# Reworked start-up pipeline: batch element 0's second T product and its two reads move into the slot schedule, with double-buffered gnorm and ssum

A Trainium2 kernel in raw Bass, reviewed for correctness before it was run.

## The reference

~~~python
import numpy as np
import jax
import jax.numpy as jnp
def _softmax(x, axis=-1):
    return jax.nn.softmax(x, axis=axis)
def _gelu(x):
    return jax.nn.gelu(x, approximate=True)
def _silu(x):
    return jax.nn.silu(x)
def _sigmoid(x):
    return jax.nn.sigmoid(x)
def _layernorm(x, axis=-1, eps=1e-05):
    m = jnp.mean(x, axis=axis, keepdims=True)
    v = jnp.var(x, axis=axis, keepdims=True)
    return (x - m) / jnp.sqrt(v + eps)
def _scatter_add(tgt, idx, src, axis=0):
    return tgt.at[idx].add(src)
def _segment_sum(src, seg, n):
    return jax.ops.segment_sum(src, seg, n)
kernel_name = 'mk_conv_preact_d1_conv_nhwc16_r2_6c1e6b'
def setup_inputs(seed: int=0):
    np.random.seed(seed)
    _w = jnp.asarray
    def _rec_inputs():
        import jax
        import jax.numpy as jnp
        _gk = jax.random.key(seed)
        x = -0.0002928 + 1 * jax.random.normal(jax.random.fold_in(_gk, 1), (8, 256, 32, 16), jnp.float32)
        return x
    x = _rec_inputs()
    def _L0_conv_setup():
        import jax, jax.numpy as jnp
        import numpy as np
        B, S, C_IN, M = (8, 256, 32, 16)
        C_OUT, N_HEADS = (32, 8)
        C_H = C_OUT * N_HEADS
        def _mv_linear(x, W, b):
            return jnp.einsum('oc,bscm->bsom', W, x) + b[None, None, :, None]
        key = jax.random.key(seed)
        ks = jax.random.split(key, 9)
        scale = 0.02
        return {'x': jax.random.normal(ks[0], (B, S, C_IN, M), dtype=jnp.float32), 'Wq': jax.random.normal(ks[1], (C_H, C_IN), dtype=jnp.float32) * scale, 'bq': jnp.zeros((C_H,), dtype=jnp.float32), 'Wk': jax.random.normal(ks[2], (C_H, C_IN), dtype=jnp.float32) * scale, 'bk': jnp.zeros((C_H,), dtype=jnp.float32), 'Wv': jax.random.normal(ks[3], (C_H, C_IN), dtype=jnp.float32) * scale, 'bv': jnp.zeros((C_H,), dtype=jnp.float32), 'Wo': jax.random.normal(ks[4], (C_OUT, C_H), dtype=jnp.float32) * scale, 'bo': jnp.zeros((C_OUT,), dtype=jnp.float32)}
    _L0_conv_all = _L0_conv_setup()
    _L0_conv_in = {k: v for k, v in _L0_conv_all.items() if k in ('Wq', 'bq', 'Wk', 'bk', 'Wv', 'bv', 'Wo', 'bo')}
    del _L0_conv_all
    return {'x': x, 'L0_conv_Wq': _L0_conv_in['Wq'], 'L0_conv_bq': _L0_conv_in['bq'], 'L0_conv_Wk': _L0_conv_in['Wk'], 'L0_conv_bk': _L0_conv_in['bk'], 'L0_conv_Wv': _L0_conv_in['Wv'], 'L0_conv_bv': _L0_conv_in['bv'], 'L0_conv_Wo': _L0_conv_in['Wo'], 'L0_conv_bo': _L0_conv_in['bo']}
def reference(x, L0_conv_Wq, L0_conv_bq, L0_conv_Wk, L0_conv_bk, L0_conv_Wv, L0_conv_bv, L0_conv_Wo, L0_conv_bo):
    import jax
    import jax.numpy as jnp
    def _L0_conv_ref(x, Wq, bq, Wk, bk, Wv, bv, Wo, bo):
        import jax, jax.numpy as jnp
        import numpy as np
        B, S, C_IN, M = (8, 256, 32, 16)
        C_OUT, N_HEADS = (32, 8)
        C_H = C_OUT * N_HEADS
        def _mv_linear(x, W, b):
            return jnp.einsum('oc,bscm->bsom', W, x) + b[None, None, :, None]
        Q = _mv_linear(x, Wq, bq)
        K = _mv_linear(x, Wk, bk)
        V = _mv_linear(x, Wv, bv)
        Vp = jnp.transpose(V, (0, 3, 1, 2))
        Kt = jnp.transpose(K, (0, 3, 1, 2))
        Qp = jnp.transpose(Q, (0, 3, 2, 1))
        QK = Qp @ Kt
        A = jax.nn.softmax(QK, axis=-1)
        out = jnp.einsum('bmcC,bmsC->bsCm', A, Vp)
        return _mv_linear(out, Wo, bo)
    def _gn(v, G=8, eps=1e-05):
        B_, H_, W_, C_ = v.shape
        g = v.reshape(B_, H_, W_, G, C_ // G)
        m = jnp.mean(g, axis=(1, 2, 4), keepdims=True)
        s = jnp.var(g, axis=(1, 2, 4), keepdims=True)
        return ((g - m) / jnp.sqrt(s + eps)).reshape(v.shape)
    def _ln_c(v, eps=1e-06):
        m = jnp.mean(v, axis=-1, keepdims=True)
        s = jnp.var(v, axis=-1, keepdims=True)
        return (v - m) / jnp.sqrt(s + eps)
    def _ln_t(v, eps=1e-05):
        m = jnp.mean(v, axis=-1, keepdims=True)
        s = jnp.var(v, axis=-1, keepdims=True)
        return (v - m) / jnp.sqrt(s + eps)
    def _to_tokens(v):
        B_, H_, W_, C_ = v.shape
        return v.reshape(B_, H_ * W_, C_)
    def _from_tokens(t, like):
        return t.reshape(like.shape)
    x = x + _L0_conv_ref(_gn(x), L0_conv_Wq, L0_conv_bq, L0_conv_Wk, L0_conv_bk, L0_conv_Wv, L0_conv_bv, L0_conv_Wo, L0_conv_bo)
    return x
_drawn_inputs = setup_inputs
def setup_inputs(seed=0):
    import zlib
    import numpy as np
    out = dict(_drawn_inputs(seed))
    spreads = {'L0_conv_bq': (0.0, 0.388),
     'L0_conv_bk': (0.0, 0.338),
     'L0_conv_bv': (0.0, 0.1),
     'L0_conv_bo': (0.0, 0.1)}
    factors = {'L0_conv_Wq': 8.0, 'L0_conv_Wk': 3.111}
    for name, (base, spread) in spreads.items():
        noise = np.random.default_rng([zlib.crc32(name.encode()), seed]).standard_normal(out[name].shape)
        drawn = base * np.exp(spread * noise) if base else spread * noise
        out[name] = jnp.asarray(drawn.astype(out[name].dtype))
    for name, factor in factors.items():
        out[name] = (out[name] * factor).astype(out[name].dtype)
    return out
~~~

## The kernel before

This version passed the check below.

Parts that the change does not touch are left out, as marked.

~~~python
import numpy as np
from contextlib import ExitStack
import concourse.bass as bass
from concourse import mybir
B, S, C, M = 8, 256, 32, 16
CH = 256
G = 8
P = 128
Q = P // C
T = M // Q
SC = S // P
HC = CH // P
PER_GROUP = S * C * (M // G)
EPS = 1e-5
NP = 3
ST = NP * (C + 1)
DIAG = 0
SAME = DIAG + C
MEAN = SAME + P
PICK = MEAN + 2 * P
ONES = PICK + M
LOMASK = ONES + C
OWN = LOMASK + 1
PAIR = OWN + Q
BLO = PAIR + 2
TLO = BLO + 1
PICKT = TLO + 1
NCONST = PICKT + T
ANCHOR = {1: 1, 2: 12, 3: 24, 4: 37, **{j: M * (j - 2) + 3 for j in range(5, B)}}
CHAIN = dict(
    sum_rows=-19, mean=-16, gram=-11, variance=-6, t01_product=0, tb_product=3, t23_product=4,
    sum_groups=-18, read_mean=-15, read_gram=-9, sum_diagonal=-8, read_variance=-5,
    read_t0=1, read_t1=2, read_tb=4, read_t2=5, read_t3=6,
)
NEVER = -1000
HI_FIRST, SPLIT_WQ = 6, 9
EARLY = {
    1: {**CHAIN, **dict(sum_rows=NEVER, mean=NEVER, gram=NEVER, sum_groups=NEVER, read_mean=NEVER, read_gram=NEVER,
                        sum_diagonal=NEVER, variance=-1, read_variance=-1, t23_product=2, tb_product=1,
                        read_t0=0, read_t1=1, read_tb=2, read_t2=3, read_t3=4)},
    2: {**CHAIN, **dict(sum_rows=-11, mean=-9, gram=-7, variance=-4, sum_groups=-11, read_mean=-9,
                        read_gram=-6, sum_diagonal=-5, read_variance=-4)},
    3: {**CHAIN, **dict(sum_rows=-14, mean=-12, gram=-10, sum_groups=-13, read_mean=-11)},
    4: {**CHAIN, **dict(sum_rows=-17, mean=-14, sum_groups=-16, read_mean=-13)},
    5: {**CHAIN, **dict(sum_rows=-18, sum_groups=-17)},
}
OUT = dict(read_acc=3, a_columns=4, read_a=6, weights=12, read_weights=14,
           y01_product=11, read_y01=12, y23_product=15)
OUT_LAST = dict(read_acc=3, a_columns=4, read_a=5, weights=8, read_weights=10,
                y01_product=1, read_y01=3, y23_product=2, read_y23=4,
                y01_second=12, read_y01_second=13, y23_second=13, read_y23_second=14)
def due(step, slot):
    for j, anchor in ANCHOR.items():
        if slot == anchor + EARLY.get(j, CHAIN)[step]:
            return j
    return None
def shape_constants():
    p = np.arange(P)
    k = np.zeros((P, NCONST), np.float32)
    k[p, DIAG + p % C] = 1.0
    k[:, SAME:SAME + P] = (p[:, None] // (2 * C) == p[None, :] // (2 * C)) / PER_GROUP
    for hf in range(2):
        rows = (p // C) % 2 == hf
        k[rows, MEAN + hf * P:MEAN + (hf + 1) * P] = -1.0 / (PER_GROUP * C)
    for m in range(M):
        k[C * (m % Q) + m // Q, PICK + m] = 1.0
# ... lines 67 to 78 left out
def build(nc, x_rows, x_cols, wq_stack, wq_rep, bq_rep, wk_rep, bk_rep, wv, wo, bv, bo_rep, consts, y_cols):
    f32 = mybir.dt.float32
    f32r = mybir.dt.float32r
    ALU = mybir.AluOpType
    ACT = mybir.ActivationFunctionType
    AX = mybir.AxisListType
    NS = 4
    NE = 2 * Q
    LEAD = 2
    AHEAD = 3
    ctx = ExitStack()
    with ctx:
        def sb(name, shape, dt=f32):
            return ctx.enter_context(nc.sbuf_tensor(name, shape, dt))
        def bank(name):
            return ctx.enter_context(nc.psum_tensor(name, [P, 512], f32))
        def sem(name):
            return ctx.enter_context(nc.semaphore(name))
# ... lines 97 to 105 left out
        bq_rows = sb("bq_rows", [P, T, CH], f32r)
        bk_sb = sb("bk_sb", [P, CH])
        wv_sb = sb("wv_sb", [P, HC, C])
        wo_sb = sb("wo_sb", [P, HC, C])
# ... lines 110 to 113 left out
        half = sb("half", [P, T])
        xs = sb("xs", [P, B, SC, M, C])
        xT = sb("xT", [P, B, T, S])
        xc = sb("xc", [P, SC, M, C + 1])
        xcT = sb("xcT", [P, 2, T, S])
        part = sb("part", [P, G // 2])
        nm = sb("nm", [P, G])
        nm_own = sb("nm_own", [P, T, 2])
        nmT = sb("nmT", [P, B, T])
        gram = sb("gram", [P, T, C + 1])
        gdiag = sb("gdiag", [P, T, C])
        trace = sb("trace", [P, T])
        vare = sb("vare", [P, T])
        rs2 = sb("rs2", [P, T])
        rs = sb("rs", [P, B, T])
        gnorm = sb("gnorm", [P, T, C])
        ssum = sb("ssum", [P, T])
        sblk = sb("sblk", [P, 2, Q, T])
        sblk_first = sb("sblk_first", [P, Q, C // T, T])
        tb_rows = sb("tb_rows", [P, CH])
        tb_hi = sb("tb_hi", [P, CH], f32r)
        tb_st = sb("tb_st", [P, CH], f32r)
        t_sb = sb("t_sb", [P, 2, T + 1, CH])
        t_parts = sb("t_parts", [P, 2, 2, T + 1, CH], f32r)
        stack = sb("stack", [ST, 2, Q, T, CH], f32r)
        negmax = sb("negmax", [P, NS, HC])
        rowsum = sb("rowsum", [P, NE // Q, Q, HC])
        e_sb = sb("e_sb", [P, NE, HC, CH])
        recip = sb("recip", [P, T, Q, HC, C])
        a_sb = sb("a_sb", [P, CH])
        aT = sb("aT", [P, HC, M])
        ws = sb("ws", [P, HC, T, Q, C])
# ... lines 146 to 218 left out
        def stat_bank(j):
            return acc if j == 1 else bx
        def t23_bank(j):
            return {0: bx}.get(j, bz)
        def y23_bank(j):
# ... lines 224 to 232 left out
        def _(sp):
# ... lines 234 to 237 left out
            def stack_up(j):
# ... lines 239 to 248 left out
                def bias(part):
                    dst = stack[NP * C:NP * C + 2, side] if part == 0 else stack[NP * C + 2:ST, side]
                    src = t_parts[0:2 * M, side, 0, T, :] if part == 0 else t_parts[0:M, side, 1, T, :]
                    sp.dma_start(dst.bitcast(f32), src.bitcast(f32)).then_inc(bias_stacked[side], 16)
                for q in range(Q):
                    high(q)
# ... lines 255 to 285 left out
        def _(pe):
            def sum_rows(j):
                src = rows_of(pe, j)
                dst = stat_bank(j)
                if j == 2:
                    pe.wait_ge(t_read, T)
                if j >= 3:
                    pe.wait_ge(vare_done, j)
                for ch in range(SC):
                    for hf in range(2):
                        k = 2 * ch + hf
                        mm = nc.tensor.matmul(dst[C * k:C * k + C, 0:CH], ones_m,
                                              src[:, ch, 8 * hf:8 * hf + 8, :].rearrange("p m c -> p (m c)"),
                                              start=True, stop=True)
                mm.then_inc(part_mm, 1)
            def mean(j):
                pe.wait_ge(part_done, j + 1)
                dst = stat_bank(j)
                for hf in range(2):
                    mm = nc.tensor.matmul(dst[:, 4 * hf:4 * hf + 4], k_sb[:, MEAN + P * hf:MEAN + P * hf + P],
                                          part[:, :], start=True, stop=True)
                mm.then_inc(mean_mm, 1)
            def gram_of(j):
                pe.wait_ge(mean_done, j + 1)
                pe.wait_ge(centred, j + 1)
                if j < 2:
                    pe.wait_ge(centred_by_dve, j + 1)
                if j == 0:
                    pe.wait_ge(set_zeros, 1)
                dst = stat_bank(j)
                for t in range(T):
                    for ch in range(SC):
                        for q in range(Q):
                            mm = nc.tensor.matmul(dst[C * q:C * q + C, (C + 1) * t:(C + 1) * (t + 1)],
                                                  xc[:, ch, Q * t + q, 0:C], xc[:, ch, Q * t + q, :],
                                                  start=(ch == 0), stop=(ch == SC - 1))
                mm.then_inc(gram_mm, 1)
            def variance(j):
                pe.wait_ge(gram_done, j + 1)
                pe.wait_ge(trace_done, j + 1)
                nc.tensor.matmul(stat_bank(j)[:, 0:T], same_m, trace[:, :], start=True, stop=True).then_inc(var_mm, 1)
            def t_product(j, first, done, dst):
                pe.wait_ge(gnorm_done, j + 1)
                if first == 0:
                    after(pe, t_read, T * j)
                    after(pe, y23_read, j - 4)
                elif dst is bz:
                    pe.wait_ge(t_read, T * j + 2)
                for i in range(2):
                    for q in range(Q):
                        rows = slice(C * q, C * q + C)
                        mm = nc.tensor.matmul(dst[rows, CH * i:CH * i + CH], gnorm[rows, first + i, :],
                                              wk_sb[rows, :], start=True, stop=True)
                mm.then_inc(done, 1)
            def tb_product(j):
                pe.wait_ge(sblk_done, j + 1)
                after(pe, tb_done, j)
                after(pe, a_done, j - 2)
                nc.tensor.matmul(by[0:2 * M, 0:CH], sblk[:, :, :, :].rearrange("p k q t -> p (k q t)"), wk_sb[:, :],
                                 start=True, stop=True).then_inc(tb_mm, 1)
            def tb_product_first():
                pe.wait_ge(sblk_done, 1)
                nc.tensor.matmul(by[:, 0:CH], sblk_first[:, :, :, :].rearrange("p q k t -> p (q k t)"), wk_sb[:, :],
                                 start=True, stop=True).then_inc(tb_mm, 1)
            def score_first(halves):
                for p, h in halves:
                    t, q = p // Q, p % Q
                    pe.wait_ge(t_read, t + 1)
                    after(pe, exped, p - NS + 1)
                    rows = slice(C * q, C * q + C)
                    nc.tensor.matmul(s_bank[p % NS][:, CH * h:CH * h + CH], wq_sb[rows, P * h:P * h + P],
                                     t_sb[rows, 0, t, :], start=True, stop=False)
                for p, h in halves:
                    t, q = p // Q, p % Q
                    rows = slice(C * q, C * q + NP * T)
                    mm = nc.tensor.matmul(s_bank[p % NS][:, CH * h:CH * h + CH], bq_rows[rows, t, P * h:P * h + P],
                                          tb_st[rows, :], start=False, stop=True)
                    if h == HC - 1:
                        mm.then_inc(scores, 1)
            def score(b, p):
                if b == 0:
                    score_first([(p, 1), (p + 1, 0)] if p + 1 < M else [(p, 1)])
                    return
                side = b % 2
# ... lines 370 to 375 left out
                for h in range(HC):
                    mm = nc.tensor.matmul(s_bank[p % NS][:, CH * h:CH * h + CH], wq_st[:, P * h:P * h + P],
                                          stack[:, side, p % Q, p // Q, :], start=True, stop=True)
                mm.then_inc(scores, 1)
            def column_sums(b, t, h):
                if h == 0:
# ... lines 382 to 390 left out
                if h == HC - 1:
                    mm.then_inc(summed, 1)
            def a_columns(j):
                if j == 0:
# ... lines 395 to 398 left out
                for h in range(HC):
                    mm = nc.tensor.matmul(by[:, M * h:M * h + M], a_sb[:, P * h:P * h + P], pick_m,
                                          start=True, stop=True)
                mm.then_inc(a_mm, 1)
            def weights(j):
                pe.wait_ge(ws_done, j + 1)
# ... lines 405 to 410 left out
                for h in range(HC):
                    for q in range(Q):
                        a_q = aT[:, h, :].rearrange("p (t q) -> p t q", q=Q)[:, :, q]
                        mm = nc.tensor.matmul(by[C * q:C * q + C, P:P + T], wobv[:, h, :], a_q,
                                              start=(h == 0), stop=(h == HC - 1))
                mm.then_inc(w_mm, 1)
            def y_product(j, first, done):
                pe.wait_ge(wf_done, j + 1)
                pe.wait_ge(xcT_done, j + 1)
                dst = bz if first == 0 else y23_bank(j)
                pe.wait_ge(t_read, T * (min(j + 5, B) if j < B - 3 else B))
                after(pe, y01_read, j)
                after(pe, y23_read, j)
# ... lines 424 to 427 left out
                for i in range(2):
                    for q in range(Q):
                        rows = slice(C * q, C * q + C)
                        mm = nc.tensor.matmul(dst[rows, S * i:S * i + S], wf[rows, j % 2, first + i, :],
                                              xcT[rows, j % 2, first + i, :], start=True, stop=True)
                mm.then_inc(done, 1)
            def element(b):
                last = b == B - 1
                at = OUT_LAST if last else OUT
                for p in range(M):
# ... lines 438 to 440 left out
                    elif not last:
                        score(b + 1, p + AHEAD - M)
                    if (j := due("sum_rows", slot)) is not None:
                        sum_rows(j)
                    if slot >= Q + 1 and p % Q in (1, 2):
                        n = (slot - Q - 1) // Q
                        column_sums(n // T, n % T, p % Q - 1)
                    if b >= 1 and p == at["a_columns"]:
                        a_columns(b - 1)
                    if (j := due("mean", slot)) is not None:
                        mean(j)
                    if (j := due("t01_product", slot)) is not None:
                        t_product(j, 0, t01_mm, bz)
                    if (j := due("tb_product", slot)) is not None:
                        tb_product(j)
                    if (j := due("t23_product", slot)) is not None:
                        t_product(j, 2, t23_mm, bz)
                    if (j := due("gram", slot)) is not None:
                        gram_of(j)
                    if b >= 1 and p == at["weights"]:
                        weights(b - 1)
                    if b >= 2 and p == at["y01_product"]:
                        y_product(b - 2, 0, y01_mm)
                    if (j := due("variance", slot)) is not None:
                        variance(j)
                    if b >= 2 and p == at["y23_product"]:
                        y_product(b - 2, 2, y23_mm)
                    if last and p == at["y01_second"]:
                        y_product(b - 1, 0, y01_mm)
                    if last and p == at["y23_second"]:
                        y_product(b - 1, 2, y23_mm)
            pe.wait_ge(k_loaded, 16)
            sum_rows(0)
            mean(0)
            sum_rows(1)
            gram_of(0)
            mean(1)
            variance(0)
            pe.wait_ge(w_loaded, 16 * 8)
            t_product(0, 0, t01_mm, bz)
            tb_product_first()
            t_product(0, 2, t23_mm, t23_bank(0))
            pe.wait_ge(bq_done, 1)
            pe.wait_ge(tb_split, 2)
            score_first([(0, 0)])
            score(0, 0)
            gram_of(1)
            for p in range(1, AHEAD):
                score(0, p)
            for b in range(B):
                element(b)
            for h in range(HC):
                column_sums(B - 1, T - 1, h)
            a_columns(B - 1)
            weights(B - 1)
            y_product(B - 1, 0, y01_mm)
            y_product(B - 1, 2, y23_mm)
        @block.vector
        def _(dve):
            def sum_groups(j):
                dve.wait_ge(part_mm, j + 1)
                after(dve, mean_mm, j)
                nc.vector.tensor_reduce(part[:, :], stat_bank(j)[:, 0:CH].rearrange("p (g e) -> p g e", g=G // 2),
                                        op=ALU.add, axis=AX.X).then_inc(part_done, 1)
            def read_mean(j):
                dve.wait_ge(mean_mm, j + 1)
                after(dve, centred, j)
                after(dve, nm_own_done, j)
                nc.vector.tensor_copy(nm[:, :], stat_bank(j)[:, 0:G]).then_inc(mean_done, 1)
            def read_gram(j):
                dve.wait_ge(gram_mm, j + 1)
                after(dve, sblk_done, j)
                nc.vector.tensor_copy(gram[:, :, :].rearrange("p t c -> p (t c)"),
                                      stat_bank(j)[:, 0:T * (C + 1)]).then_inc(gram_done, 1)
            def sum_diagonal(j):
                dve.wait_ge(diag_done, j + 1)
                nc.vector.tensor_reduce(trace[:, :], gdiag[:, :, :], op=ALU.add, axis=AX.X).then_inc(trace_done, 1)
            def read_variance(j):
                dve.wait_ge(var_mm, j + 1)
                after(dve, rs_done, j)
                nc.vector.tensor_scalar(vare[:, :], stat_bank(j)[:, 0:T], EPS, None, ALU.add).then_inc(vare_done, 1)
            def read_t(j, t):
                dve.wait_ge(t01_mm if t < 2 else t23_mm, j + 1)
                dve.wait_ge(ssum_done, j + 1)
                after(dve, parts_done, j - 2)
                if j == 2:
                    dve.wait_ge(scores, M)
                src = bz if t < 2 else t23_bank(j)
                mm = nc.vector.scalar_tensor_tensor(t_sb[:, j % 2, t, :], bk_sb[:, :], ssum[:, t:t + 1],
                                                    src[:, CH * (t % 2):CH * (t % 2) + CH], ALU.mult, ALU.add)
                mm.then_inc(t_read, 1)
            def read_tb(j):
                dve.wait_ge(tb_mm, j + 1)
                after(dve, parts_done, j - 2)
                nc.vector.scalar_tensor_tensor(t_sb[0:2 * M, j % 2, T, :], bk_sb[0:2 * M, :], rows_all[0:2 * M, :],
                                               by[0:2 * M, 0:CH], ALU.mult, ALU.add).then_inc(tb_done, 1)
            def high_part(j):
                dve.wait_ge(t_read, T * (j + 1))
                dve.wait_ge(tb_done, j + 1)
                nc.vector.tensor_copy(t_parts[:, j % 2, 0].rearrange("p t n -> p (t n)"),
                                      t_sb[:, j % 2].rearrange("p t n -> p (t n)")).then_inc(hi_done, 1)
            def maximum(b, p):
                dve.wait_ge(scores, M * b + p + 1)
                nc.vector.tensor_reduce(negmax[:, p % NS, :],
                                        s_bank[p % NS][:, :].rearrange("p (h n) -> p h n", h=HC),
                                        op=ALU.max, axis=AX.X, negate=True).then_inc(maxed, 1)
            def invert(b, t):
                dve.wait_ge(exped, M * b + Q * (t + 1))
                nc.vector.reciprocal(recip[:, t, :, :, t], rowsum[:, t % 2, :, :]).then_inc(inverted, 1)
            def read_acc(j):
                dve.wait_ge(summed, T * (j + 1))
                after(dve, a_mm, j)
                nc.vector.tensor_copy(a_sb[:, :], acc[:, 0:CH]).then_inc(acc_read, 1)
            def read_a(j):
                dve.wait_ge(a_mm, j + 1)
                after(dve, w_mm, j)
                nc.vector.tensor_copy(aT[:, :, :].rearrange("p h m -> p (h m)"),
                                      by[:, 0:HC * M]).then_inc(a_done, 1)
            def read_weights(j):
                dve.wait_ge(w_mm, j + 1)
                dve.wait_ge(rs_done, j + 1)
                after(dve, wf_done, j)
                nc.vector.tensor_tensor(wn[:, :, :], by[:, 0:T * C].rearrange("p (t c) -> p t c", t=T),
                                        rs[:, j, :, None].to_broadcast([P, T, C]), ALU.mult).then_inc(wn_done, 1)
            def read_bias(j):
                dve.wait_ge(w_mm, j + 1)
# ... lines 567 to 579 left out
            def element(b):
                last = b == B - 1
                at = OUT_LAST if last else OUT
                for p in range(M):
# ... lines 584 to 615 left out
                    if (j := due("read_gram", slot)) is not None:
                        read_gram(j)
                    if (j := due("sum_diagonal", slot)) is not None:
                        sum_diagonal(j)
                    if (j := due("read_variance", slot)) is not None:
                        read_variance(j)
                    if b >= 1 and p == at["read_weights"]:
                        read_weights(b - 1)
# ... lines 624 to 628 left out
            def centre_chunk(j):
                dve.wait_ge(mean_done, j + 1)
                after(dve, gram_mm, j)
                shift = nm[:, :, None, None].to_broadcast([P, G, M // G, C])
                nc.vector.tensor_tensor(xc[:, 0, :, 0:C].rearrange("p (g k) c -> p g k c", g=G),
                                        rows_of(dve, j)[:, 0].rearrange("p (g k) c -> p g k c", g=G), shift, ALU.add
                                        ).then_inc(centred_by_dve, 1)
            def split_wq():
                dve.wait_ge(w_loaded, 16 * 8)
                nc.vector.tensor_copy(wq_hi[:, :], wq_raw[:, :]).then_inc(set_dve, 1)
                dve.wait_ge(set_dve, 1)
                nc.vector.scalar_tensor_tensor(wq_st[:, :], wq_hi[:, :].bitcast(f32),
                                               k_sb[0:ST, LOMASK:LOMASK + 1], wq_raw[:, :], ALU.mult, ALU.add
                                               ).then_inc(set_dve, 1)
            def split_bq():
                dve.wait_ge(bq_loaded, 16)
                nc.vector.tensor_copy(bq_hi[:, :], bq_sb[:, :]).then_inc(bq_split, 1)
                dve.wait_ge(bq_split, 1)
                nc.vector.scalar_tensor_tensor(bq_st[:, :], bq_hi[:, :].bitcast(f32), k_sb[:, BLO:BLO + 1], bq_sb[:, :],
                                               ALU.mult, ALU.add).then_inc(bq_split, 1)
            def diagonal_first():
                dve.wait_ge(gram_mm, 1)
                nc.vector.tensor_tensor(gdiag[:, :, :], bx[:, 0:T * (C + 1)].rearrange("p (t c) -> p t c", t=T)[:, :, 0:C],
                                        diag_m[:, None, :].to_broadcast([P, T, C]), ALU.mult
                                        ).then_inc(diag_done, 1)
            def scaled_first():
                dve.wait_ge(vare_done, 1)
                nc.vector.reciprocal(rs2[:, :], vare[:, :]).then_inc(rs2_done, 1)
                dve.wait_ge(rs2_done, 1)
                nc.vector.tensor_tensor(gnorm[:, :, :], gram[:, :, 0:C], rs2[:, :, None].to_broadcast([P, T, C]),
                                        ALU.mult).then_inc(gnorm_done, 1)
            def read_tb_first():
                dve.wait_ge(tb_mm, 1)
                nc.vector.scalar_tensor_tensor(tb_rows[:, :], bk_sb[:, :], rows_all[:, :], by[:, 0:CH],
                                               ALU.mult, ALU.add).then_inc(tb_done, 1)
                dve.wait_ge(tb_done, 1)
                nc.vector.tensor_copy(tb_hi[:, :], tb_rows[:, :]).then_inc(tb_split, 1)
                dve.wait_ge(tb_split, 1)
                nc.vector.scalar_tensor_tensor(tb_st[:, :], tb_hi[:, :].bitcast(f32), k_sb[:, TLO:TLO + 1], tb_rows[:, :],
                                               ALU.mult, ALU.add).then_inc(tb_split, 1)
            dve.wait_ge(k_loaded, 16)
            sum_groups(0)
            split_bq()
            read_mean(0)
            centre_chunk(0)
            sum_groups(1)
            diagonal_first()
            read_gram(0)
            sum_diagonal(0)
            read_mean(1)
            read_variance(0)
            scaled_first()
            centre_chunk(1)
            dve.wait_ge(w_loaded, 16 * 8)
            dve.wait_ge(set_zeros, 2)
            read_t(0, 0)
            read_tb_first()
            read_t(0, 1)
            read_t(0, 2)
            read_t(0, 3)
            maximum(0, 0)
            read_gram(1)
            sum_diagonal(1)
            maximum(0, 1)
            for b in range(B):
                element(b)
            def scale_wo_last(j):
                dve.wait_ge(a_done, j + 1)
                dve.wait_ge(w_mm, j)
                nc.vector.tensor_tensor(ws[:, :, :, :, :].rearrange("p h t q c -> p h (t q) c"),
                                        wo_sb[:, :, None, :].to_broadcast([P, HC, M, C]),
                                        aT[:, :, :, None].to_broadcast([P, HC, M, C]), ALU.mult
                                        ).then_inc(ws_done, 1)
            def add_identity_last(j):
                dve.wait_ge(wn_done, j + 1)
                nc.vector.tensor_tensor(wf[:, j % 2], wn[:, :, :], diag_m[:, None, :].to_broadcast([P, T, C]),
                                        ALU.add).then_inc(wf_done, 1)
            invert(B - 1, T - 1)
# ... lines 707 to 714 left out
        def _(act):
# ... lines 716 to 744 left out
            for dst, src in ((wk_sb, wk_rep), (bk_sb, bk_rep), (wq_sb, wq_rep), (wq_raw, wq_stack),
                             (bv_sb, bv), (bo_sb, bo_rep)):
                act.dma_start(dst[:, :], src).then_inc(w_loaded, 16)
            for dst, src in ((wo_sb, wo), (wv_sb, wv)):
                act.dma_start(dst[:, :, :], src.rearrange("(h p) c -> p h c", p=P)).then_inc(w_loaded, 16)
            nc.scalar.preload_act_table(ACT.Exp)
            for b in range(B):
                element(b)
            read_y01(B - 1)
        @block.gpsimd
        def _(pool):
            def centre_rows(j, chunks=range(SC)):
                pool.wait_ge(mean_done, j + 1)
                src = rows_of(pool, j)
                after(pool, gram_mm, j)
                for ch in chunks:
                    shift = nm[:, :, None, None].to_broadcast([P, G, M // G, C])
                    last = nc.gpsimd.tensor_tensor(
                        xc[:, ch, :, 0:C].rearrange("p (g k) c -> p g k c", g=G),
                        src[:, ch, :, :].rearrange("p (g k) c -> p g k c", g=G), shift, ALU.add)
                last.then_inc(centred, 1)
            def column_means(j):
                after(pool, mean_cols_done, j)
                nc.gpsimd.tensor_tensor(nm_own[:, :, :], nm[:, :].rearrange("p (t k) -> p t k", k=2),
                                        pair_m[:, None, :].to_broadcast([P, T, 2]), ALU.mult).then_inc(nm_own_done, 1)
                pool.wait_ge(nm_own_done, j + 1)
                nc.gpsimd.tensor_tensor(nmT[:, j, :], nm_own[:, :, 0], nm_own[:, :, 1], ALU.add
                                        ).then_inc(mean_cols_done, 1)
            def diagonal(j):
                pool.wait_ge(gram_done, j + 1)
                after(pool, trace_done, j)
                nc.gpsimd.tensor_tensor(gdiag[:, :, :], gram[:, :, 0:C],
                                        diag_m[:, None, :].to_broadcast([P, T, C]), ALU.mult
                                        ).then_inc(diag_done, 1)
            def power(j):
                pool.wait_ge(vare_done, j + 1)
                nc.gpsimd.tensor_tensor(rs[:, j, :], vare[:, :], half[:, :], ALU.pow).then_inc(rs_done, 1)
            def scaled_gram(j):
                pool.wait_ge(rs_done, j + 1)
                nc.gpsimd.tensor_tensor(rs2[:, :], rs[:, j, :], rs[:, j, :], ALU.mult).then_inc(rs2_done, 1)
                pool.wait_ge(rs2_done, j + 1)
                after(pool, t23_mm, j)
                nc.gpsimd.tensor_tensor(gnorm[:, :, :], gram[:, :, 0:C],
                                        rs2[:, :, None].to_broadcast([P, T, C]), ALU.mult).then_inc(gnorm_done, 1)
            def scaled_sums(j):
                pool.wait_ge(rs_done, j + 1)
                after(pool, tb_mm, j)
                after(pool, t_read, T * j)
                nc.gpsimd.tensor_tensor(ssum[:, :], gram[:, :, C], rs[:, j, :], ALU.mult).then_inc(ssum_done, 1)
                pool.wait_ge(ssum_done, j + 1)
                if j == 0:
                    shape = [P, Q, C // T, T]
                    nc.gpsimd.tensor_tensor(sblk_first[:, :, :, :], ssum[:, None, None, :].to_broadcast(shape),
                                            own_m[:, :, None, None].to_broadcast(shape), ALU.mult
                                            ).then_inc(sblk_done, 1)
                    return
                nc.gpsimd.tensor_tensor(sblk[:, :, :, :], ssum[:, None, None, :].to_broadcast([P, 2, Q, T]),
                                        own_m[:, None, :, None].to_broadcast([P, 2, Q, T]), ALU.mult
                                        ).then_inc(sblk_done, 1)
            def high_part(j):
                pool.wait_ge(t_read, T * (j + 1))
                pool.wait_ge(tb_done, j + 1)
                nc.gpsimd.tensor_copy(t_parts[:, j % 2, 0].rearrange("p t n -> p (t n)"),
                                      t_sb[:, j % 2].rearrange("p t n -> p (t n)")).then_inc(hi_done, 1)
            def low_part(j):
                pool.wait_ge(hi_done, j)
                nc.gpsimd.tensor_tensor(t_parts[:, j % 2, 1], t_sb[:, j % 2], t_parts[:, j % 2, 0].bitcast(f32),
                                        ALU.subtract).then_inc(parts_done, 1)
            def centre_cols(j):
                pool.wait_ge(xT_loaded[j], 16)
                pool.wait_ge(mean_cols_done, j + 1)
                after(pool, y23_mm, j - 1)
                nc.gpsimd.tensor_tensor(xcT[:, j % 2], xT[:, j], nmT[:, j, :, None].to_broadcast([P, T, S]), ALU.add
                                        ).then_inc(xcT_done, 1)
            def scale_wo(j):
                pool.wait_ge(a_done, j + 1)
                after(pool, w_mm, j)
                nc.gpsimd.tensor_tensor(ws[:, :, :, :, :].rearrange("p h t q c -> p h (t q) c"),
                                        wo_sb[:, :, None, :].to_broadcast([P, HC, M, C]),
                                        aT[:, :, :, None].to_broadcast([P, HC, M, C]), ALU.mult
                                        ).then_inc(ws_done, 1)
            def add_identity(j):
                pool.wait_ge(wn_done, j + 1)
                after(pool, y23_mm, j - 1)
                nc.gpsimd.tensor_tensor(wf[:, j % 2], wn[:, :, :], diag_m[:, None, :].to_broadcast([P, T, C]),
                                        ALU.add).then_inc(wf_done, 1)
            nc.gpsimd.memset(half[:, :], -0.5)
            nc.gpsimd.memset(rows_all[:, :], float(S))
            nc.gpsimd.memset(t_sb[:, :, T, :], 0.0)
            nc.gpsimd.memset(xc[:, :, :, C:C + 1], 1.0).then_inc(set_zeros, 1)
            nc.gpsimd.memset(recip[:, :, :, :, :], 0.0).then_inc(set_zeros, 1)
            pool.wait_ge(bq_split, 2)
            nc.gpsimd.tensor_tensor(bq_rows[:, :, :], bq_st[:, None, :].bitcast(f32).to_broadcast([P, T, CH]),
                                    k_sb[:, PICKT:PICKT + T, None].to_broadcast([P, T, CH]), ALU.mult
                                    ).then_inc(bq_done, 1)
            centre_rows(0, chunks=(1,))
            column_means(0)
            centre_rows(1, chunks=(1,))
            power(0)
            scaled_sums(0)
            column_means(1)
            diagonal(1)
            power(1)
            scaled_gram(1)
            scaled_sums(1)
            pool.wait_ge(w_loaded, 16 * 8)
            for h in range(HC):
                last = nc.gpsimd.tensor_scalar(wobv[:, h], wo_sb[:, h, :], bv_sb[:, h:h + 1], 0.0, ALU.mult, ALU.add)
            last.then_inc(set_pool, 1)
            centre_rows(2)
            column_means(2)
            diagonal(2)
            low_part(1)
# ... lines 858 to 860 left out
            def element(b):
                if b >= 1:
                    centre_cols(b - 1)
                if b + 3 < B:
                    centre_rows(b + 3)
                    column_means(b + 3)
                if b >= 1:
                    scale_wo(b - 1)
# ... lines 869 to 883 left out
def kernel(x, L0_conv_Wq, L0_conv_bq, L0_conv_Wk, L0_conv_bk, L0_conv_Wv, L0_conv_bv, L0_conv_Wo, L0_conv_bo):
# ... lines 885 to 888 left out
    arrays = {
# ... lines 890 to 899 left out
        "bo_rep": np.tile(bo, Q)[:, None],
# ... lines 901 to 904 left out
    args = [nc.dram_tensor(name, a.shape, mybir.dt.from_np(a.dtype), kind="ExternalInput").ap()
            for name, a in arrays.items()]
    y = nc.dram_tensor("y_cols", (B, P, T, S), mybir.dt.float32, kind="ExternalOutput").ap()
# ... lines 908 to 911 left out
~~~

## The change

The change shortens the prologue so that the first scores start earlier. Element 0's second T product and its two reads move from the prologue into slots 0 and 1. Element 1's Gram steps move forward within the prologue, and its variance steps move into it. `gnorm` and `ssum` get two sides, so element 1's scaled statistics can be produced while element 0's are still in use, and the anchor of element 2 and the offsets of elements 2 to 4 are shifted to fit.

~~~diff
--- before.py
+++ after.py
@@ -25,24 +25,25 @@
 BLO = PAIR + 2
 TLO = BLO + 1
 PICKT = TLO + 1
 NCONST = PICKT + T
-ANCHOR = {1: 1, 2: 12, 3: 24, 4: 37, **{j: M * (j - 2) + 3 for j in range(5, B)}}
+ANCHOR = {0: 0, 1: 1, 2: 13, 3: 24, 4: 37, **{j: M * (j - 2) + 3 for j in range(5, B)}}
 CHAIN = dict(
     sum_rows=-19, mean=-16, gram=-11, variance=-6, t01_product=0, tb_product=3, t23_product=4,
     sum_groups=-18, read_mean=-15, read_gram=-9, sum_diagonal=-8, read_variance=-5,
     read_t0=1, read_t1=2, read_tb=4, read_t2=5, read_t3=6,
 )
 NEVER = -1000
 HI_FIRST, SPLIT_WQ = 6, 9
 EARLY = {
-    1: {**CHAIN, **dict(sum_rows=NEVER, mean=NEVER, gram=NEVER, sum_groups=NEVER, read_mean=NEVER, read_gram=NEVER,
-                        sum_diagonal=NEVER, variance=-1, read_variance=-1, t23_product=2, tb_product=1,
-                        read_t0=0, read_t1=1, read_tb=2, read_t2=3, read_t3=4)},
-    2: {**CHAIN, **dict(sum_rows=-11, mean=-9, gram=-7, variance=-4, sum_groups=-11, read_mean=-9,
-                        read_gram=-6, sum_diagonal=-5, read_variance=-4)},
-    3: {**CHAIN, **dict(sum_rows=-14, mean=-12, gram=-10, sum_groups=-13, read_mean=-11)},
-    4: {**CHAIN, **dict(sum_rows=-17, mean=-14, sum_groups=-16, read_mean=-13)},
+    0: {**dict.fromkeys(CHAIN, NEVER), **dict(t23_product=0, read_t2=0, read_t3=1)},
+    1: {**dict.fromkeys(CHAIN, NEVER), **dict(t01_product=0, tb_product=1, t23_product=2,
+                                              read_t0=0, read_t1=1, read_tb=2, read_t2=3, read_t3=4)},
+    2: {**CHAIN, **dict(sum_rows=-11, mean=-9, gram=-6, variance=-4, sum_groups=-11, read_mean=-9,
+                        read_gram=-5, sum_diagonal=-4, read_variance=-3)},
+    3: {**CHAIN, **dict(sum_rows=-13, mean=-11, gram=-9, variance=-5, sum_groups=-12, read_mean=-10,
+                        read_gram=-7, sum_diagonal=-6, read_variance=-4)},
+    4: {**CHAIN, **dict(sum_rows=-16, mean=-13, gram=-10, sum_groups=-15, read_mean=-12, read_gram=-8, sum_diagonal=-7)},
     5: {**CHAIN, **dict(sum_rows=-18, sum_groups=-17)},
 }
 OUT = dict(read_acc=3, a_columns=4, read_a=6, weights=12, read_weights=14,
            y01_product=11, read_y01=12, y23_product=15)
@@ -125,10 +126,10 @@
         trace = sb("trace", [P, T])
         vare = sb("vare", [P, T])
         rs2 = sb("rs2", [P, T])
         rs = sb("rs", [P, B, T])
-        gnorm = sb("gnorm", [P, T, C])
-        ssum = sb("ssum", [P, T])
+        gnorm = sb("gnorm", [P, 2, T, C])
+        ssum = sb("ssum", [P, 2, T])
         sblk = sb("sblk", [P, 2, Q, T])
         sblk_first = sb("sblk_first", [P, Q, C // T, T])
         tb_rows = sb("tb_rows", [P, CH])
         tb_hi = sb("tb_hi", [P, CH], f32r)
@@ -326,16 +327,16 @@
                 nc.tensor.matmul(stat_bank(j)[:, 0:T], same_m, trace[:, :], start=True, stop=True).then_inc(var_mm, 1)
             def t_product(j, first, done, dst):
                 pe.wait_ge(gnorm_done, j + 1)
                 if first == 0:
-                    after(pe, t_read, T * j)
+                    after(pe, t_read, 2 if j == 1 else T * j)
                     after(pe, y23_read, j - 4)
                 elif dst is bz:
                     pe.wait_ge(t_read, T * j + 2)
                 for i in range(2):
                     for q in range(Q):
                         rows = slice(C * q, C * q + C)
-                        mm = nc.tensor.matmul(dst[rows, CH * i:CH * i + CH], gnorm[rows, first + i, :],
+                        mm = nc.tensor.matmul(dst[rows, CH * i:CH * i + CH], gnorm[rows, j % 2, first + i, :],
                                               wk_sb[rows, :], start=True, stop=True)
                 mm.then_inc(done, 1)
             def tb_product(j):
                 pe.wait_ge(sblk_done, j + 1)
@@ -478,16 +479,16 @@
             variance(0)
             pe.wait_ge(w_loaded, 16 * 8)
             t_product(0, 0, t01_mm, bz)
             tb_product_first()
-            t_product(0, 2, t23_mm, t23_bank(0))
+            gram_of(1)
             pe.wait_ge(bq_done, 1)
             pe.wait_ge(tb_split, 2)
             score_first([(0, 0)])
             score(0, 0)
-            gram_of(1)
-            for p in range(1, AHEAD):
-                score(0, p)
+            score(0, 1)
+            variance(1)
+            score(0, 2)
             for b in range(B):
                 element(b)
             for h in range(HC):
                 column_sums(B - 1, T - 1, h)
@@ -525,9 +526,9 @@
                 after(dve, parts_done, j - 2)
                 if j == 2:
                     dve.wait_ge(scores, M)
                 src = bz if t < 2 else t23_bank(j)
-                mm = nc.vector.scalar_tensor_tensor(t_sb[:, j % 2, t, :], bk_sb[:, :], ssum[:, t:t + 1],
+                mm = nc.vector.scalar_tensor_tensor(t_sb[:, j % 2, t, :], bk_sb[:, :], ssum[:, j % 2, t:t + 1],
                                                     src[:, CH * (t % 2):CH * (t % 2) + CH], ALU.mult, ALU.add)
                 mm.then_inc(t_read, 1)
             def read_tb(j):
                 dve.wait_ge(tb_mm, j + 1)
@@ -654,9 +655,9 @@
             def scaled_first():
                 dve.wait_ge(vare_done, 1)
                 nc.vector.reciprocal(rs2[:, :], vare[:, :]).then_inc(rs2_done, 1)
                 dve.wait_ge(rs2_done, 1)
-                nc.vector.tensor_tensor(gnorm[:, :, :], gram[:, :, 0:C], rs2[:, :, None].to_broadcast([P, T, C]),
+                nc.vector.tensor_tensor(gnorm[:, 0], gram[:, :, 0:C], rs2[:, :, None].to_broadcast([P, T, C]),
                                         ALU.mult).then_inc(gnorm_done, 1)
             def read_tb_first():
                 dve.wait_ge(tb_mm, 1)
                 nc.vector.scalar_tensor_tensor(tb_rows[:, :], bk_sb[:, :], rows_all[:, :], by[:, 0:CH],
@@ -682,14 +683,13 @@
             dve.wait_ge(w_loaded, 16 * 8)
             dve.wait_ge(set_zeros, 2)
             read_t(0, 0)
             read_tb_first()
+            read_gram(1)
             read_t(0, 1)
-            read_t(0, 2)
-            read_t(0, 3)
+            sum_diagonal(1)
             maximum(0, 0)
-            read_gram(1)
-            sum_diagonal(1)
+            read_variance(1)
             maximum(0, 1)
             for b in range(B):
                 element(b)
             def scale_wo_last(j):
@@ -782,24 +782,24 @@
             def scaled_gram(j):
                 pool.wait_ge(rs_done, j + 1)
                 nc.gpsimd.tensor_tensor(rs2[:, :], rs[:, j, :], rs[:, j, :], ALU.mult).then_inc(rs2_done, 1)
                 pool.wait_ge(rs2_done, j + 1)
-                after(pool, t23_mm, j)
-                nc.gpsimd.tensor_tensor(gnorm[:, :, :], gram[:, :, 0:C],
+                after(pool, t23_mm, j - 1)
+                nc.gpsimd.tensor_tensor(gnorm[:, j % 2], gram[:, :, 0:C],
                                         rs2[:, :, None].to_broadcast([P, T, C]), ALU.mult).then_inc(gnorm_done, 1)
             def scaled_sums(j):
                 pool.wait_ge(rs_done, j + 1)
                 after(pool, tb_mm, j)
-                after(pool, t_read, T * j)
-                nc.gpsimd.tensor_tensor(ssum[:, :], gram[:, :, C], rs[:, j, :], ALU.mult).then_inc(ssum_done, 1)
+                after(pool, t_read, T * (j - 1))
+                nc.gpsimd.tensor_tensor(ssum[:, j % 2], gram[:, :, C], rs[:, j, :], ALU.mult).then_inc(ssum_done, 1)
                 pool.wait_ge(ssum_done, j + 1)
                 if j == 0:
                     shape = [P, Q, C // T, T]
-                    nc.gpsimd.tensor_tensor(sblk_first[:, :, :, :], ssum[:, None, None, :].to_broadcast(shape),
+                    nc.gpsimd.tensor_tensor(sblk_first[:, :, :, :], ssum[:, j % 2, None, None, :].to_broadcast(shape),
                                             own_m[:, :, None, None].to_broadcast(shape), ALU.mult
                                             ).then_inc(sblk_done, 1)
                     return
-                nc.gpsimd.tensor_tensor(sblk[:, :, :, :], ssum[:, None, None, :].to_broadcast([P, 2, Q, T]),
+                nc.gpsimd.tensor_tensor(sblk[:, :, :, :], ssum[:, j % 2, None, None, :].to_broadcast([P, 2, Q, T]),
                                         own_m[:, None, :, None].to_broadcast([P, 2, Q, T]), ALU.mult
                                         ).then_inc(sblk_done, 1)
             def high_part(j):
                 pool.wait_ge(t_read, T * (j + 1))
@@ -832,14 +832,14 @@
             nc.gpsimd.memset(rows_all[:, :], float(S))
             nc.gpsimd.memset(t_sb[:, :, T, :], 0.0)
             nc.gpsimd.memset(xc[:, :, :, C:C + 1], 1.0).then_inc(set_zeros, 1)
             nc.gpsimd.memset(recip[:, :, :, :, :], 0.0).then_inc(set_zeros, 1)
+            centre_rows(0, chunks=(1,))
+            column_means(0)
             pool.wait_ge(bq_split, 2)
             nc.gpsimd.tensor_tensor(bq_rows[:, :, :], bq_st[:, None, :].bitcast(f32).to_broadcast([P, T, CH]),
                                     k_sb[:, PICKT:PICKT + T, None].to_broadcast([P, T, CH]), ALU.mult
                                     ).then_inc(bq_done, 1)
-            centre_rows(0, chunks=(1,))
-            column_means(0)
             centre_rows(1, chunks=(1,))
             power(0)
             scaled_sums(0)
             column_means(1)
~~~

## The check

The check is the build for the chip, then a run in the instruction-level simulator with its race detector on. The run must end, and the outputs must be finite and agree with the reference within bounds. The ways it can end:

A. it passes
B. a data race: two accesses to the same memory (SBUF, PSUM or DRAM) that nothing orders, a PSUM bank conflict among them
C. a semaphore race: a wait that different increments can meet, or an increment or clear that is not ordered with a wait and can change what the wait sees
D. deadlock or hang: instructions wait on each other for ever, whether the build finds the cycle, the simulator stops, or the run times out
E. NaN or inf turns up in an output or on the way
F. wrong values: finite, but they differ from the reference by more than the check allows
G. a read of memory that was never written or still holds another tile's data, or an access out of bounds
H. the build refuses the kernel: no space, an operand or instruction that the hardware rules do not allow, or a check of the builder such as low-precision accumulation
I. the chip stops the program with an error

## The review, before the run

**T banks of element 0 (least trusted).**
- The old prologue called `t_product(0, 2, t23_mm, t23_bank(0))`, and `t23_bank` maps 0 to `bx`. That call is gone.
- Element 0's second product now comes from `EARLY[0]` with `t23_product=0` and anchor 0. It therefore runs through the slot dispatcher, which the change leaves as `t_product(j, 2, t23_mm, bz)`. The result goes to `bz`.
- The reader is also unchanged: `src = bz if t < 2 else t23_bank(j)`. For j=0 and t=2,3 it reads `bx`.
- `read_t` waits for `t23_mm >= 1`, which the product into the wrong bank satisfies. Nothing blocks.
- `t01_product(1)` waits only for `t_read >= 2`, then overwrites `bz`. That wait is sound only if element 0's second product is in `bx`.

**What `bx` holds at that point.**
- Before slot 1 its writers are `sum_rows(0)` (columns 0:256), `mean(0)` (0:8), `gram_of(0)` (0:132) and `variance(0)` (0:4).
- `read_t(0, 2)` at slot 0 reads columns 0:256. These are finite but stale statistics.
- `read_t(0, 3)` at slot 1 reads columns 256:512. The visible code has no earlier write there, because the removed call was their first writer. `sum_rows(2)` covers only 0:256.
- `start=True` does not help. The Trainium skill's PSUM page says it clears written bits over the bank, not data.
- The simulator's fill for unwritten memory is NaN, so `t_sb[:, 0, 3, :]` becomes NaN. Scores 12 to 15 of batch element 0 would inherit it.

**`t_read` as a counter.**
- Slot 1 now holds both `read_t3` of element 0 and `read_t0` of element 1. Their order is in omitted lines.
- If `read_t(1, 0)` comes first, it supplies the fourth increment. `sum_rows(2)`, which waits for `t_read >= T`, may then write `bx` while `read_t(0, 3)` reads the same bank. The columns differ, but the bank and quadrants are the same.
- This is a second suspicion. At best it coincides with the unwritten read.
- The score wait of `t_read >= 4` for p=12 is also covered by `exped >= 9`. That follows later DVE maxima.

**Progress through the prologue: safe.**
- PE `gram_of(1)` needs `centred >= 2`, `centred_by_dve >= 2` and `mean_done >= 2`. All are issued before DVE waits in `read_gram(1)`.
- Pool's `diagonal(1)` follows `gram_done >= 2`, and `sum_diagonal(1)` precedes PE's `variance(1)`. `read_variance(1)` is met by `variance(1)`, which follows `score(0, 1)`.
- Moving `centre_rows(0)` ahead of the `bq_split` wait puts `bq_done` behind `mean_done >= 1`, which closes no cycle: PE issues `sum_rows(0)` and `mean(0)` before it waits for `bq_done`.
- PE slot 0 needs `exped >= 1` and slot 1 needs `exped >= 2`. Both come from the prologue maxima.
- `t23_product(1)` waits for `t_read >= 6`, which is reached by the end of slot 2.

**`gnorm` and `ssum` sides: safe.**
- `gnorm[:, 0]` is reused by j=2 after `t23_mm >= 1`, and `gnorm[:, 1]` by j=3 after `t23_mm >= 2`.
- `ssum` waits for `T * (j - 1)` reads. All consumers index `j % 2`.
- `sblk` stays single and is guarded by `tb_mm`.

**`gram`, `vare`, `rs2`, `trace`: safe.** `read_gram(1)` waits for `sblk_done >= 1`, and its wait for `gram_mm >= 2` covers DVE's own `scaled_first`, since PE waits for `gnorm_done >= 1` before `gram_of(1)`. `read_variance(1)` waits for `rs_done >= 1`. Pool's `rs2` write follows `vare_done >= 2`, which comes after `scaled_first`.

**Statistics schedule for j=2 to 5: safe.** `read_variance` falls at slots 10, 20 and 32. The next `sum_rows` calls are at 11, 21 and 33 and wait on `vare_done`. No step has two elements due in one slot.

**Shapes: safe.** `gnorm[rows, j % 2, first + i, :]` is 32 by 32, and `ssum[:, j % 2, t:t + 1]` is `[P, 1]`. The added SBUF is small.

**Numerics.** If NaN were not raised, the stale `bx[:, 0:256]` would still make T for scores 8 to 11 of element 0 wrong.

A 3%, B 16%, C 2%, D 3%, E 46%, F 6%, G 22%, H 1%, I 1%.

Forecast: E

## The result

The version read memory that it had not written, or went out of bounds.

~~~text
RuntimeError: Attempt to read data for psum tensor bx (id: 6) accessed memory that's uninitialized
~~~

## The repair

A later version passed the same check. Against the failing version:

~~~diff
--- before.py
+++ after.py
@@ -30,20 +30,20 @@
 CHAIN = dict(
     sum_rows=-19, mean=-16, gram=-11, variance=-6, t01_product=0, tb_product=3, t23_product=4,
     sum_groups=-18, read_mean=-15, read_gram=-9, sum_diagonal=-8, read_variance=-5,
     read_t0=1, read_t1=2, read_tb=4, read_t2=5, read_t3=6,
 )
 NEVER = -1000
 HI_FIRST, SPLIT_WQ = 6, 9
 EARLY = {
     0: {**dict.fromkeys(CHAIN, NEVER), **dict(t23_product=0, read_t2=0, read_t3=1)},
-    1: {**dict.fromkeys(CHAIN, NEVER), **dict(t01_product=0, tb_product=1, t23_product=2,
-                                              read_t0=0, read_t1=1, read_tb=2, read_t2=3, read_t3=4)},
+    1: {**dict.fromkeys(CHAIN, NEVER), **dict(t01_product=0, tb_product=1, t23_product=3,
+                                              read_t0=1, read_t1=2, read_tb=2, read_t2=3, read_t3=4)},
     2: {**CHAIN, **dict(sum_rows=-11, mean=-9, gram=-6, variance=-4, sum_groups=-11, read_mean=-9,
                         read_gram=-5, sum_diagonal=-4, read_variance=-3)},
     3: {**CHAIN, **dict(sum_rows=-13, mean=-11, gram=-9, variance=-5, sum_groups=-12, read_mean=-10,
                         read_gram=-7, sum_diagonal=-6, read_variance=-4)},
     4: {**CHAIN, **dict(sum_rows=-16, mean=-13, gram=-10, sum_groups=-15, read_mean=-12, read_gram=-8, sum_diagonal=-7)},
     5: {**CHAIN, **dict(sum_rows=-18, sum_groups=-17)},
 }
 OUT = dict(read_acc=3, a_columns=4, read_a=6, weights=12, read_weights=14,
            y01_product=11, read_y01=12, y23_product=15)
@@ -449,19 +449,19 @@
                     if b >= 1 and p == at["a_columns"]:
                         a_columns(b - 1)
                     if (j := due("mean", slot)) is not None:
                         mean(j)
                     if (j := due("t01_product", slot)) is not None:
                         t_product(j, 0, t01_mm, bz)
                     if (j := due("tb_product", slot)) is not None:
                         tb_product(j)
                     if (j := due("t23_product", slot)) is not None:
-                        t_product(j, 2, t23_mm, bz)
+                        t_product(j, 2, t23_mm, t23_bank(j))
                     if (j := due("gram", slot)) is not None:
                         gram_of(j)
                     if b >= 1 and p == at["weights"]:
                         weights(b - 1)
                     if b >= 2 and p == at["y01_product"]:
                         y_product(b - 2, 0, y01_mm)
                     if (j := due("variance", slot)) is not None:
                         variance(j)
                     if b >= 2 and p == at["y23_product"]:
~~~

## Which parts matter

Each of these was run through the same check:

- only the part of the repair at lines 39 to 40 (from `1: {**dict.fromkeys(CHAIN, NEVER), **dict(t01_product=0, tb_product=1,`) of the failing version: read memory that it had not written, or went out of bounds, as before
- only the part of the repair at lines 458 to 458 (from `t_product(j, 2, t23_mm, bz)`) of the failing version: failed with a data race ("PsumBankConflict: PSUM bank conflict (core 0): PE WRITE(bx) and the earlier DVE READ(bx) both use PSUM bank 5, partitions 0-31, and nothing orders them: the earlier instruction is DVE instruction #29 and engine PE is only synchronized with DVE instructions through #28. Two engines may not access one 2048-byte PSUM bank within the same 32-partition quadrant at the same time, reads included and whether or not their bytes overlap (here partitions 0-127 on DVE and 0-31 on PE): the bank is one single-ported RAM per partition and the hardware does not arbitrat")

## Why

The second T product of element 0 and the reads of it use different PSUM banks. The prologue used to call `t_product(0, 2, t23_mm, t23_bank(0))`, and `t23_bank` returns `bx` for j=0. The change removes that call and makes the step due through `0: {..., **dict(t23_product=0, read_t2=0, read_t3=1)}`.

The slot dispatcher was left as `t_product(j, 2, t23_mm, bz)`. Until then it had served only elements 1 and up, for which `t23_bank(j)` is `bz` anyway. For j=0 it writes `bz`, while `read_t` still takes `src = bz if t < 2 else t23_bank(j)`, which is `bx`.

No semaphore exposes the mismatch. The product into `bz` increments `t23_mm`, so the wait in `read_t` is met. `read_t(0, 2)`, due at slot 0, reads columns 0:256 of `bx`. `sum_rows(0)` wrote those on all 128 partitions, so stale statistics come back. `read_t(0, 3)`, due at slot 1, reads columns 256:512. In the printed code only the removed call wrote that half so early. The tool says "Attempt to read data for psum tensor bx (id: 6) accessed memory that's uninitialized". It names no instruction, but the column arithmetic points to this read.

The repair line `t_product(j, 2, t23_mm, t23_bank(j))` cures this by sending the product to the bank that is read. It changes nothing for j of 1 and up. The other repaired part alone left the read failing as before.

The bank line alone then failed with an unordered PE write to `bx` after a DVE read of `bx`. This is a second fault of the same change, in how `t_read` is counted.

- `sum_rows(2)` falls at slot 13 - 11 = 2, writes `bx`, and waits for `t_read >= T`, which is 4.
- The prologue gives two increments and `read_t(0, 2)` the third.
- At slot 1 both `read_t(0, 3)` and `read_t(1, 0)` are due. If `read_t(1, 0)` is issued first, it supplies the fourth increment, and the wait is met before `read_t(0, 3)` is done.

The message agrees: PE is synchronized "only" through DVE #28, the read is #29, and the PE write covers partitions 0-31, as the first matmul of `sum_rows` does. The printed DVE prologue issues 24 instructions, waits not counted. With one maximum and one read in slot 0, and one maximum and two reads in slot 1, the last read is the 29th. The order inside a slot is not in the printed code, so this is a fit rather than a proof.

The repair sets `read_t0=1`, so `read_t(1, 0)` moves to slot 2. The fourth increment is then always `read_t(0, 3)`, and the old wait again means what it says. This is a real ordering, not a silenced check.

`read_t1=2` and `t23_product=3` move along with it. `t_product(1, 2, ...)` waits for `t_read >= 6`, which is now reached at slot 3. By the printed code these two values look like scheduling rather than correctness, but no run separates them. Both parts of the repair are needed: neither passes alone. The new sides of `gnorm` and `ssum` are untouched by the repair.

## On a chip

Both faults could do harm on a chip. By the code, T for t=2 and t=3 of element 0 would be built from stale statistics and from whatever the other half of `bx` held, and the Trainium skill's PSUM page says data persists across kernels in a process, so the first fault by itself would give a wrong result with no error raised. If the second fault's accesses overlapped in time, that page says a bank collision ends in status 1004 and wrong data.

## The review in hindsight

The review named the cause exactly: the dispatcher's fixed `bz`, the reader's `t23_bank(j)`, and columns 256:512 of `bx` with no earlier writer. It still chose E, with G at 22%.

The step that went wrong is "The simulator's fill for unwritten memory is NaN, so `t_sb[:, 0, 3, :]` becomes NaN". It followed the value through the read and assumed the read would be allowed. The simulator stopped at the access itself, which comes earlier than any NaN in `t_sb`. Once the analysis had shown a read of a region with no writer, "never written" was the first event and G the direct name for it.

The second suspicion was also borne out, as far as the message shows. "If `read_t(1, 0)` comes first, it supplies the fourth increment" fits the race that the run with only the bank line reported. The review gave it B at 16% and treated it correctly as secondary.

## What to carry to other kernels

When a call moves from straight-line code into a shared dispatcher, compare every argument of the old call with the dispatcher's fixed ones, and check that producer and consumer pick the bank by the same expression. A semaphore shows that a step ran, not that it wrote where the reader looks.

When reads of two batch elements share one counting semaphore, list which read supplies each increment in issue order: a wait for N names the N-th increment, not a particular read. After finding one fault, continue to the next, since here a bank race stood behind the unwritten read.
